# A change to a kernel

A Trainium2 kernel in raw Bass. Each change is traced through the code before it is run; then its result is given, and at the end why.

## The inputs

From the reference program:

~~~python
kernel_name = 'mk_macaron_d2_jaxref_r8_f7df9a'
~~~

The reference program's inputs, by name, type and shape:

~~~text
L0_attn_x: float32 [2, 1024, 256]
L0_attn_ln1_g: float32 [256]
L0_attn_ln1_b: float32 [256]
L0_attn_ln2_g: float32 [256]
L0_attn_ln2_b: float32 [256]
L0_attn_tm_decay: float32 [256]
L0_attn_tm_first: float32 [256]
L0_attn_tm_mk: float32 [1, 1, 256]
L0_attn_tm_mv: float32 [1, 1, 256]
L0_attn_tm_mr: float32 [1, 1, 256]
L0_attn_Wk: float32 [256, 256]
L0_attn_Wv: float32 [256, 256]
L0_attn_Wr: float32 [256, 256]
L0_attn_Wo: float32 [256, 256]
L0_attn_cm_mk: float32 [1, 1, 256]
L0_attn_cm_mr: float32 [1, 1, 256]
L0_attn_Wkey: float32 [1024, 256]
L0_attn_Wval: float32 [256, 1024]
L0_attn_Wcr: float32 [256, 256]
L0_ffn_gate_w: float32 [256, 8]
L0_ffn_w_gate: float32 [8, 256, 176]
L0_ffn_w_up: float32 [8, 256, 176]
L0_ffn_w_down: float32 [8, 176, 256]
L0_ffn_sw_gate: float32 [256, 352]
L0_ffn_sw_up: float32 [256, 352]
L0_ffn_sw_down: float32 [352, 256]
L1_attn_W_in: float32 [768, 256]
L1_attn_b_in: float32 [768]
L1_attn_W_out: float32 [256, 256]
L1_attn_b_out: float32 [256]
L1_ffn_gate_w: float32 [256, 32]
L1_ffn_wg: float32 [32, 256, 96]
L1_ffn_wu: float32 [32, 256, 96]
L1_ffn_wd: float32 [32, 96, 256]
L1_ffn_sg: float32 [256, 192]
L1_ffn_su: float32 [256, 192]
L1_ffn_sd: float32 [192, 256]
~~~

## The kernel

This version passes the check below. Parts that the changes do not touch are left out, as marked.

~~~python
import math
from contextlib import ExitStack
import concourse.bass as bass
from concourse import mybir
F32 = mybir.dt.float32
F32R = mybir.dt.float32r
I32 = mybir.dt.int32
ACT = mybir.ActivationFunctionType
ALU = mybir.AluOpType
AX = mybir.AxisListType
P = 128
D = 256
KD = D // P
BATCH, SEQ = 2, 1024
NTOK = BATCH * SEQ
BT = 512
NB = NTOK // BT
NT = BT // P
TT = NTOK // P
ST = SEQ // P
# ... lines 21 to 28 left out
        self.E, self.K, self.H, self.parts = experts, top, width, parts
# ... lines 30 to 35 left out
        self.NG = NT * top
# ... lines 37 to 39 left out
LY = [Layer(8, 2, 176, 2), Layer(32, 6, 96, 1)]
LAYER = [LY[0], LY[0], LY[1], LY[1]]
PAIR0 = [0, LY[0].PAIRS, 2 * LY[0].PAIRS, 2 * LY[0].PAIRS + LY[1].PAIRS]
GATHER0 = [0, NB * LY[0].NG, 2 * NB * LY[0].NG, 2 * NB * LY[0].NG + NB * LY[1].NG]
# ... lines 44 to 47 left out
HID = 8
# ... lines 49 to 53 left out
WCOL = {"k1": 0, "k1p": 1, "k2": 2, "q1": 3, "q1p": 4, "q2": 5, "v1": 6, "v2": 7}
# ... lines 55 to 58 left out
        self.first, self.last = c == 0, c == n - 1
        self.prods = prods
        self.H = H1 if kind == "s1" else P
def chunk_table():
    table, runs, group, prods = [], {}, [0], [0]
    def add(key, kind, f, b, n, banks):
        first = len(table)
# ... lines 66 to 85 left out
STAGES = 2 + NB
DRAIN = [ch for b in range(NB) for ch in RUN["s", 1, b][0]]
def program(nc, x_in, w0s, w0e, wsq, wa0, w1, wsh1, win, wout, gate0, gate1, vecs, rope, bcol, brow, ident_in, tri_in, cvec_in, xd, yd, out):
# ... lines 89 to 105 left out
    with ExitStack() as ctx:
# ... lines 107 to 138 left out
        mv = sb("mv", [P, TT, 2], F32)
# ... lines 140 to 143 left out
        XT = sb("XT", [P, TT, D], F32)
        xnt = sb("xnt", [P, TT, D], F32)
# ... lines 146 to 177 left out
        XA = inside("XA", [P, 2, NT, D], F32)
        kw_at = upto[0]
        KW = inside("KW", [P, KD, BT], F32)
        Tm = inside("Tm", [P, KD, BT], F32)
        SG = inside("SG", [P, KD, BT], F32)
        Hb = [inside("Hb0", [P, KD, BT + 1], F32)]
        Dl = inside("Dl", [P, KD, BT], F32)
        M = [inside(f"M{i}", [P, KD, BT], F32) for i in range(2)] + [sb("M2", [P, KD, BT], F32, xt_at)]
# ... lines 186 to 211 left out
        BCOL = inside("BCOL", [P, 8], F32)
# ... lines 213 to 236 left out
        ps = ctx.enter_context(nc.psum_tensor("ps", [P, 8, BT], F32))
        YB, A_BANK, B_BANK = 0, 4, 6
# ... lines 239 to 269 left out
        WK, WV, WR, WO, WCR = range(5)
        def col(name, k):
            return vec[:, VCOL[name] + k:VCOL[name] + k + 1]
# ... lines 273 to 278 left out
        hi_split, w_ready = sem("hi_split"), sem("w_ready")
        w0e_in, wsq_in, w1_in, sh1_in, att_in = sem("w0e_in"), sem("wsq_in"), sem("w1_in"), sem("sh1_in"), sem("att_in")
# ... lines 281 to 283 left out
        g_used, out_sent, dv = sem("g_used"), sem("out_sent"), sem("dv")
# ... lines 285 to 290 left out
        T1_NORM, T2_NORM, AT_NORM = NormSems("nt1"), NormSems("nt2"), NormSems("nat")
# ... lines 292 to 325 left out
        class Mix0Sems:
            def __init__(self):
# ... lines 328 to 343 left out
                self.xa = sem("a0_xa")
# ... lines 345 to 372 left out
        RT, CK, TL, A0, A1 = RouteSems(), ChunkSems(), TileSems(), Mix0Sems(), AttnSems()
        pieces = [(w0s[c], W0S, 2 * c * CW0, CW0) for c in range(SH0)] + [(wa0[h], WH, 2 * h * SQW, SQW) for h in range(HID)]
        SPLIT0, SPLIT1 = SH0, SH0 + HID
# ... lines 376 to 385 left out
        def _(sp):
# ... lines 387 to 398 left out
            rows, left = NTOK, LY[0].ROWS
            while left:
                n = min(rows, left)
                sp.dma_start(xd[0][LY[0].ROWS - left:LY[0].ROWS - left + n], x_in[0:n]).then_inc(filled[0], 16)
# ... lines 403 to 406 left out
            sp.dma_start(WSQ[:], wsq).then_inc(wsq_in, 16)
            def tiles(f, between=None):
                ly = LAYER[f]
                q0, q1 = PAIR0[f], PAIR0[f] + ly.PAIRS
                behind = 6 if f < 2 else 7
                def send(q):
                    sp.wait_ge(TL.y, q + 1)
                    m = ly.tiles_in(q - q0)
                    sp.dma_start(pairs_of(yd[f // 2])[q - q0][:, 0:m], yo[:, q % Y_RING, 0:m]).then_inc(TL.sent[q % Y_RING], 16)
                sp.wait_ge(scattered[f], 16 * NB * ly.NG)
                for i in range(ly.PAIRS):
                    q = PAIR0[f] + i
                    if i >= X_RING:
                        sp.wait_ge(TL.turned, q - X_RING + 1)
                    m = ly.tiles_in(i)
                    sp.dma_start(xd_in[:, q % X_RING, 0:m], pairs_of(xd[f // 2])[i][:, 0:m]).then_inc(TL.landed[q % X_RING], 16)
                    if between:
                        between(i)
                    if i >= behind:
                        send(q - behind)
                for q in range(q1 - behind, q1):
                    send(q)
            sp.wait_ge(w_ready, SPLIT0)
            tiles(0)
            sp.wait_ge(g_used, GATHER0[1])
# ... lines 432 to 461 left out
            for t in range(TT):
                sp.wait_ge(g_used, GATHER0[3] + (t + 1) * LY[1].K)
# ... lines 464 to 466 left out
        def _(pool):
            def split(i, raw, dst, start, n):
                nc.gpsimd.tensor_scalar(dst[:, start:start + n], raw, 1.0, 0.0, ALU.mult, ALU.add).then_inc(hi_split, 1)
                pool.wait_ge(hi_split, i + 1)
                nc.gpsimd.tensor_tensor(dst[:, start + n:start + 2 * n], raw, dst[:, start:start + n].bitcast(F32),
                                        ALU.subtract).then_inc(w_ready, 1)
# ... lines 473 to 481 left out
            def inverse_lead(b):
                pool.wait_ge(T1_NORM.var, b + 1)
                power(lead[:, 2:4, :].rearrange("p a t -> p (a t)"), lead[:, 0:2, :].rearrange("p a t -> p (a t)"),
                      2 * NT).then_inc(T1_NORM.inv, 1)
            def scatter_tile(f, t):
# ... lines 487 to 490 left out
                if t % NT == 0:
                    pool.wait_ge(RT.slots, NB * f + b + 1)
                    pool.wait_ge(F_NORM[f].rows, NT * (b + 1))
                for k in range(ly.K):
                    nc.gpsimd.indirect_dma_start(xd[f // 2][:, :], bass.IndirectOffsetOnAxis(ap=slot_of[:, t, k:k + 1], axis=0),
                                                 xnt[:, t, :], None).then_inc(scattered[f], 16)
# ... lines 497 to 499 left out
            def gather(f, t):
                ly = LAYER[f]
                sent_upto(pool, PAIR0[f] + ly.early[t])
                for m in range(t * ly.K, (t + 1) * ly.K):
                    _, k, n = gather_of(f, m)
                    if n >= G_RING:
                        pool.wait_ge(g_used, n - G_RING + 1)
# ... lines 507 to 514 left out
            inverse(F_NORM[0], 3)
            shared_weights(2)
            for b in range(NB):
                scatter(0, b)
            pool.wait_ge(wa_in, 16 * HID)
            for i in range(SPLIT0, SPLIT1):
# ... lines 521 to 532 stand in the diff
                if 0 <= b1 < NB:
                    pool.wait_ge(A0.aff1, b1 + 1)
                    if b1 >= 2:
                        pool.wait_ge(A0.crm, b1 - 1)
                    difference(b1, 0, A0.dl1)
                if 0 <= n < NB:
                    inverse(F_NORM[1], n)
                if 0 <= b2 < NB:
                    pool.wait_ge(A0.aff2, b2 + 1)
                    if b1 < NB:
                        pool.wait_ge(A0.mv, b1 + 1)
                    else:
                        pool.wait_ge(A0.crm, b2)
                    difference(b2, 1, A0.dl2)
                    pool.wait_ge(T2_NORM.rows, NT * (b2 + 1))
                    pool.wait_ge(A0.xa, b2 + 1)
                    nc.gpsimd.tensor_tensor(XT[:, tiles_of(b2), :], XT[:, tiles_of(b2), :], XA[:, b2 % 2], ALU.add).then_inc(A0.xx, 1)
                if b1 + 1 < NB:
                    inverse_lead(b1 + 1)
# ... lines 552 to 554 left out
            for b in range(STAGES - 4, NB):
# ... lines 556 to 579 left out
        def _(pe):
            mm = nc.tensor.matmul
            def turn(norm, b, src, bank):
                pe.wait_ge(norm.rows, NT * (b + 1))
                for k in range(KD):
                    for a in range(NT):
                        last = nc.tensor.transpose(ps[:, bank + k, a * P:(a + 1) * P], src[:, b * NT + a, k * P:(k + 1) * P], ident[:, :])
                last.then_inc(norm.turned, 1)
# ... lines 588 to 596 left out
            def rank(f, b, bank):
                E = LAYER[f].E
# ... lines 599 to 612 left out
            def gate_up(ch, ahead):
                if ch.kind == "c":
                    if ch.first:
                        pe.wait_ge(w_ready, SPLIT1)
                    pe.wait_ge(T2_NORM.lo, ch.b + 1)
                    x = OPC[ch.b % 2]
                else:
                    if ch.first:
                        pe.wait_ge(w_ready, SPLIT0 if ch.kind == "s0" else SPLIT2)
# ... lines 622 to 669 left out
            def tiles(f, beside=None, ahead=None, between=None):
# ... lines 671 to 746 left out
            def first_prepare():
# ... lines 748 to 752 left out
                def first_logits(b):
# ... lines 754 to 756 left out
                    E = LY[0].E
# ... lines 758 to 797 left out
            def route_logits(b):
                pe.wait_ge(F_NORM[2].hi, b + 1)
                E = LY[1].E
# ... lines 801 to 829 left out
            def project(b, i, src, done, ready):
                pe.wait_ge(ready, b + 1)
                for m in range(KD):
                    for k in range(KD):
                        last = mm(ps[:, A_BANK + m, :], square(i, k, m * P, P), src[:, k, :], start=(k == 0), stop=(k == KD - 1))
                last.then_inc(done, 1)
            def to_rows(b, i, src, done, ready, bank):
                pe.wait_ge(ready, b + 1)
                for a in range(NT):
                    for k in range(KD):
# ... lines 840 to 845 stand in the diff
                    gate_up(ch, taken_over(ch))
                    stream.append(ch)
# ... lines 848 to 854 stand in the diff
                    for j in range(max(8, len(chunks))):
# ... lines 856 to 865 stand in the diff
                                pe.wait_ge(A0.sr, b2)
                            turn(T2_NORM, b2, xnt, B_BANK)
                        if j == 3 and t1:
                            pe.wait_ge(A0.aff1, b1 + 1)
                            project(b1, WK, M[0], A0.pk, A0.mk)
# ... lines 871 to 875 left out
                        if j == 4 and t1:
                            pe.wait_ge(A0.kw, b1 + 1)
                            project(b1, WR, M[1], A0.pr, A0.mr)
                        if j == 5 and nn:
# ... lines 880 to 883 left out
                            else:
                                pe.wait_ge(A0.xa, NB)
                                if n > 1:
                                    pe.wait_ge(RT.score, NB + n)
                            turn(F_NORM[1], n, xnt, norm_bank(n))
                        if j == 5 and t1:
                            pe.wait_ge(A0.sg, b1 + 1)
                            project(b1, WV, M[0], A0.pv, A0.mv)
                        if j == 6 and nn:
                            logits(1, n, norm_bank(n))
                        if j == 6 and t1:
                            to_rows(b1, WO, M[1], A0.po, A0.wm, A_BANK)
# ... lines 896 to 960 left out
            def logits_of(b):
                pe.wait_ge(F_NORM[3].hi, b + 1)
                E = LY[1].E
# ... lines 964 to 977 left out
            def first_turns(i):
                if i == 44:
                    turn(AT_NORM, 0, xnt, B_BANK)
                if i == 55:
                    pe.wait_ge(AT_NORM.hi, 1)
                    turn(AT_NORM, 1, xnt, B_BANK)
            def window():
# ... lines 985 to 987 left out
                turn(AT_NORM, 2, xnt, B_BANK)
# ... lines 989 to 1000 left out
                turn(AT_NORM, 3, xnt, B_BANK)
# ... lines 1002 to 1011 left out
                for b in range(NB):
                    shared(3, b)
                pe.wait_ge(RT.slots, NB * 3 + NB)
                expert_row(3, A_BANK)
            pe.wait_ge(consts_in, 48)
# ... lines 1017 to 1023 stand in the diff
            expert_row(1, A_BANK)
            pe.wait_ge(CK.sum, GROUP["s", 1, 3] + 1)
            tiles(1, None, route_ahead, route_between)
            pe.wait_ge(TL.y, PAIR0[2])
            prepare2()
            pe.wait_ge(CK.sum, GROUP["s", 2, 3] + 1)
            tiles(2, first_turns)
            window()
            pe.wait_ge(CK.sum, GROUP["s", 3, 3] + 1)
            tiles(3)
        @block.scalar
        def _(act):
            fn = nc.scalar.activation
            def std(norm, b):
                act.wait_ge(norm.var, b + 1)
                fn(rs[:, 3, tiles_of(b)], rs[:, 0, tiles_of(b)], ACT.Sqrt).then_inc(norm.inv, 1)
            def rows(norm, b, src):
                act.wait_ge(norm.scale, b + 1)
                for a in range(NT):
                    t = b * NT + a
                    fn(xnt[:, t, :], src[:, a, :], ACT.Identity, bias=rs[:, 2, t:t + 1], scale=rs[:, 1, t:t + 1]).then_inc(norm.rows, 1)
            def high(f, b, bank):
                act.wait_ge(F_NORM[f].turned, b + 1)
                fn(XH[f, b][:, 0], ps[:, bank:bank + 2, :], ACT.Copy).then_inc(F_NORM[f].hi, 1)
            def score(f, b, bank):
                E = LAYER[f].E
                if f < 2:
                    act.wait_ge(RT.zed, NB * f + b + 1)
                    fn(sc[:, tiles_of(b), 0:E], sc[:, tiles_of(b), 0:E], ACT.Exp).then_inc(RT.score, 1)
                else:
                    act.wait_ge(RT.logits, NB * f + b + 1)
                    fn(sc[:, tiles_of(b), 0:E], ps[:, bank, 0:NT * E].rearrange("p (t e) -> p t e", t=NT), ACT.Sigmoid).then_inc(RT.score, 1)
            def silu(ch):
# ... lines 1057 to 1059 left out
                fn(S_of[ch.kind][0:ch.H, ch.i % 2, :], ps[0:ch.H, ch.bank, :], ACT.Silu).then_inc(CK.silu, 1)
            def hidden(ch):
# ... lines 1062 to 1067 left out
                fn(HL_of[ch.kind][0:ch.H, 0, ch.i % 2, :], S_of[ch.kind][0:ch.H, ch.i % 2, :], ACT.Copy).then_inc(CK.hi, 1)
# ... lines 1069 to 1075 left out
            def first_prepare():
# ... lines 1077 to 1079 left out
                def plain(b):
                    act.wait_ge(F_NORM[0].turned, b + 1)
                    fn(XP[b][:, :, :], ps[:, B_BANK:B_BANK + 2, :], ACT.Copy).then_inc(F_NORM[0].hi, 1)
                def split_high(b):
                    act.wait_ge(F_NORM[0].hi, b + 1)
                    fn(XH[0, b][:, 0], XP[b][:, :, :], ACT.Copy).then_inc(x_split, 1)
# ... lines 1086 to 1112 left out
            def route_plain(b):
                act.wait_ge(F_NORM[2].turned, b + 1)
                fn(X2[b][:, :, :], ps[:, TURN2:TURN2 + 2, :], ACT.Copy).then_inc(F_NORM[2].hi, 1)
            def route_split(b):
# ... lines 1117 to 1119 left out
                fn(XH[2, b][:, 0], X2[b][:, :, :], ACT.Copy).then_inc(x_split, 1)
# ... lines 1121 to 1128 left out
            def prepare2():
# ... lines 1130 to 1134 left out
                for c in range(SH1):
                    fn(WS1[:, 2 * c * EWS:(2 * c + 1) * EWS], stage1[:, c, :], ACT.Copy).then_inc(hi_split, 1)
# ... lines 1137 to 1148 left out
            def tiles(f, beside=None, between=None):
                ly = LAYER[f]
                q0, q1 = PAIR0[f], PAIR0[f] + ly.PAIRS
                hth = THT if f < 2 else 2
                def turned(q):
                    act.wait_ge(TL.turned, q + 1)
                    if q >= 2:
                        act.wait_ge(TL.gu, q - 1)
                    m = ly.tiles_in(q - q0)
                    fn(xT[:, q % 2, 0:m].rearrange("p a k t -> p (a k t)"), ps[:, TX, 0:m * D], ACT.Copy).then_inc(TL.xT, 1)
                def hturned(q):
                    act.wait_ge(TL.hturned, q + 1)
                    if q >= 2:
                        act.wait_ge(TL.down, q - 1)
                    n_h = ly.tiles_in(q - q0) * ly.parts * P
                    fn(hT[0:ly.part, q % 2].rearrange("p a t -> p (a t)")[:, 0:n_h], ps[0:ly.part, hth, 0:n_h], ACT.Copy).then_inc(TL.hT, 1)
                def gate(q):
                    act.wait_ge(TL.gu, q + 1)
                    if q >= 2:
                        act.wait_ge(TL.hturned, q - 1)
                    m = ly.tiles_in(q - q0)
                    bank = up_bank(f, q)
                    if f < 2:
                        src = ps[:, bank:bank + m, 0:ly.H]
                    else:
                        src = ps[:, bank, 0:2 * m * ly.H].rearrange("p (a u h) -> p a u h", a=m, u=2)[:, :, 0, :]
                    fn(hid[:, q % 2, 0:m, 0:ly.H], src, ACT.Silu).then_inc(TL.silu, 1)
                turned(q0)
                for q in range(q0, q1):
                    if q + 1 < q1:
                        turned(q + 1)
                    if f < 2:
                        if q > q0:
                            hturned(q - 1)
                        if between:
                            between(q - q0)
                        gate(q)
                    else:
                        gate(q)
                        if q > q0:
                            hturned(q - 1)
# ... lines 1190 to 1200 stand in the diff
            def affine(norm, b, which, gain, shift, bank, free, done):
                if b:
                    act.wait_ge(free, b)
                if b % 2:
                    fn(Hb[which][:, :, 0:1], Hb[which][:, :, BT:BT + 1], ACT.Copy).then_inc(A0.edge[which], 1)
                else:
                    fn(Hb[which][:, :, 0:1], zeros[:, :].unsqueeze(2), ACT.Copy).then_inc(A0.edge[which], 1)
                act.wait_ge(norm.turned, b + 1)
                act.wait_ge(A0.edge[which], b + 1)
# ... lines 1210 to 1220 stand in the diff
                    for j in range(max(8, len(chunks))):
                        if j < len(chunks):
                            silu(chunks[j])
                        if stream:
                            hidden(stream.pop(0))
                        if j < len(chunks):
                            stream.append(chunks[j])
                        if j == 0 and t2:
                            rows(T2_NORM, b2, XA[:, b2 % 2])
                        if j == 0 and 0 <= b2 - 1 < NB:
# ... lines 1231 to 1233 left out
                            fn(SR[:, (b2 - 1) % 2].rearrange("p a d -> p (a d)"), ps[:, B_BANK:B_BANK + 2, :].rearrange("p a n -> p (a n)"),
                               ACT.Tanh, scale=0.5).then_inc(A0.sr, 1)
                        if j == 1 and rr:
                            score(1, r, norm_bank(r))
                        if j == 1 and t1:
                            affine(T1_NORM, b1, 0, "ln1_g", "ln1_b", A_BANK, A0.mv, A0.aff1)
# ... lines 1240 to 1259 stand in the diff
                                act.wait_ge(CK.gu, RUN["c", b2 - 2][0][-1].i + 1)
                            fn(OPC[b2 % 2][:, 0], M[2][:, :, :], ACT.Copy).then_inc(T2_NORM.hi, 1)
                        if j == 5 and nn:
                            high(1, n, norm_bank(n))
                        if j == 7 and b1 + 1 < NB:
                            lead_rows(b1 + 1)
                for d, ch in enumerate(DRAIN):
# ... lines 1267 to 1271 left out
                    if d == 2:
                        rows(F_NORM[1], NB - 1, XT[:, tiles_of(NB - 1), :])
# ... lines 1274 to 1279 left out
            def flipped(b, bank):
# ... lines 1281 to 1283 left out
                fn(XF[:, b % 2], ps[:, bank:bank + 2, :], ACT.Copy).then_inc(AT_NORM.hi, 1)
            def first_turns(i):
                if i == 40:
                    rows(AT_NORM, 0, XT[:, tiles_of(0), :])
                if i == 46:
                    flipped(0, B_BANK)
                if i == 52:
                    rows(AT_NORM, 1, XT[:, tiles_of(1), :])
                if i == 57:
                    flipped(1, B_BANK)
            def keys(g):
                bank = lambda name: (len(SETS) * (g % 2) + SETS.index(name)) % 4
                col = lambda name: BCOL[:, WCOL[name]:WCOL[name] + 1]
# ... lines 1297 to 1299 left out
                fn(KB[:, g % 2, 1, :], ps[:, bank("k2"), :], ACT.Identity, bias=col("k2")).then_inc(A1.k2, 1)
                act.wait_ge(A1.k2, g + 1)
                act.wait_ge(A1.krot, g + 1)
                fn(SQ[:, :, :], KB[:, g % 2], ACT.Square).then_inc(A1.squares, 1)
# ... lines 1304 to 1308 left out
                fn(RN[:, :], ps[:, bank("ss"), 0:NT], ACT.Sqrt).then_inc(A1.std, 1)
                A1.ready(act, g, "q2")
                fn(QT[:, g % 2, 1, :], ps[:, bank("q2"), :], ACT.Identity, bias=col("q2")).then_inc(A1.q2, 1)
            def plain(b):
# ... lines 1313 to 1315 left out
                fn(X32[:, :, :], ps[:, B_BANK:B_BANK + 2, :], ACT.Copy).then_inc(F_NORM[3].hi, 1)
            def split_high(b):
                fn(XH[3, b][:, 0], ps[:, B_BANK:B_BANK + 2, :], ACT.Copy).then_inc(RT.zed, 1)
            def route_rows(b):
                std(F_NORM[3], b)
                rows(F_NORM[3], b, XT[:, tiles_of(b), :])
            def window():
                rows(AT_NORM, 2, XT[:, tiles_of(2), :])
# ... lines 1324 to 1328 left out
                rows(F_NORM[3], 0, XT[:, tiles_of(0), :])
# ... lines 1330 to 1333 left out
                rows(F_NORM[3], 1, XT[:, tiles_of(1), :])
                plain(1)
                split_high(1)
                rows(AT_NORM, 3, XT[:, tiles_of(3), :])
# ... lines 1338 to 1342 left out
                rows(F_NORM[3], 2, XT[:, tiles_of(2), :])
# ... lines 1344 to 1346 left out
                rows(F_NORM[3], 3, XT[:, tiles_of(3), :])
                score(3, 2, A_BANK + 1)
                plain(3)
                split_high(3)
                score(3, 3, A_BANK + 1)
                for b in range(NB):
                    shared(3, b)
# ... lines 1354 to 1360 stand in the diff
            tiles(2, first_turns)
            window()
            tiles(3)
        @block.vector
        def _(dve):
            tt, ts, stt, copy = nc.vector.tensor_tensor, nc.vector.tensor_scalar, nc.vector.scalar_tensor_tensor, nc.vector.tensor_copy
# ... lines 1367 to 1369 left out
                def do(self, ins):
                    self.n += 1
                    ins.then_inc(dv, 1)
                def sync(self):
                    dve.wait_ge(dv, self.n)
            st = Steps()
            def moments(b, src):
# ... lines 1377 to 1380 left out
                for a in range(NT):
                    last = nc.vector.bn_aggr(mv[:, b * NT + a, :], st6[:, a, :])
                st.do(last)
                st.sync()
            def stats(norm, b, src):
                moments(b, src)
                ts(rs[:, 0, tiles_of(b)], mv[:, tiles_of(b), 1], EPS, None, ALU.add).then_inc(norm.var, 1)
            def offsets(norm, b, root=False):
# ... lines 1389 to 1392 left out
                stt(rs[:, 2, tiles_of(b)], mv[:, tiles_of(b), 0], -1.0, rs[:, 1, tiles_of(b)], ALU.mult, ALU.mult).then_inc(norm.scale, 1)
            def lead_stats(b):
                if b:
                    dve.wait_ge(T1_NORM.rows, NT * b)
                moments(b, XT[:, tiles_of(b), :])
                st.do(ts(lead[:, 0, :], mv[:, tiles_of(b), 1], EPS, None, ALU.add))
                st.sync()
                st.do(nc.vector.reciprocal(lead[:, 1, :], lead[:, 0, :]))
                st.sync()
                st.do(tt(lead[:, 1, :], lead[:, 1, :], mv[:, tiles_of(b), 1], ALU.mult))
                st.sync()
                ts(lead[:, 1, :], lead[:, 1, :], EPS, None, ALU.add).then_inc(T1_NORM.var, 1)
            def lead_offsets(b):
                dve.wait_ge(T1_NORM.inv, b + 1)
                st.do(tt(lead[:, 3, :], lead[:, 3, :], lead[:, 2, :], ALU.mult))
                st.do(stt(lead[:, 4, :], mv[:, tiles_of(b), 0], -1.0, lead[:, 2, :], ALU.mult, ALU.mult))
                st.sync()
                stt(lead[:, 5, :], mv[:, tiles_of(b), 0], -1.0, lead[:, 3, :], ALU.mult, ALU.mult).then_inc(T1_NORM.scale, 1)
            def low(f, b, bank):
                dve.wait_ge(F_NORM[f].hi, b + 1)
                tt(XH[f, b][:, 1], ps[:, bank:bank + 2, :], XH[f, b][:, 0].bitcast(F32), ALU.subtract).then_inc(F_NORM[f].lo, 1)
            def zed(f, b, bank):
                E = LAYER[f].E
# ... lines 1416 to 1419 left out
                tt(sc[:, tiles_of(b), 0:E], logit, smax[:, :].unsqueeze(2).broadcast_to([P, NT, E]), ALU.subtract).then_inc(RT.zed, 1)
            def chosen(f, b):
                ly = LAYER[f]
                E, K, W8 = ly.E, ly.K, ly.E + 8
# ... lines 1424 to 1459 left out
                tt(nxt[:, 0, 0:E], f32(now[:, 0, 0:E]), couple[:, 1, 0:E], ALU.add).then_inc(RT.mask, 1)
            def slots(f, b, bank):
                ly = LAYER[f]
                E = ly.E
# ... lines 1464 to 1512 left out
                ts(slot_of[:, tiles_of(b), :], v8[:, tiles_of(b), :], -1.0, BIG, ALU.mult, ALU.add).then_inc(RT.slots, 1)
# ... lines 1514 to 1517 left out
                if b == NB - 1:
# ... lines 1519 to 1532 left out
                    ts(ecol[:, 13:14], ecol[:, 12:13], float(ly.EW), None, ALU.mult).then_inc(RT.ecol, 1)
# ... lines 1534 to 1539 left out
            def weight_pair(f, b, k):
                ly = LAYER[f]
                E, K = ly.E, ly.K
# ... lines 1543 to 1554 left out
            def prod(ch):
# ... lines 1556 to 1558 left out
                rows = S_of[ch.kind][0:ch.H, ch.i % 2, :]
                tt(rows, rows, ps[0:ch.H, ch.bank + 1, :], ALU.mult).then_inc(CK.prod, 1)
            def low_hidden(ch):
                dve.wait_ge(CK.hi, ch.i + 1)
                hl = HL_of[ch.kind]
                tt(hl[0:ch.H, 1, ch.i % 2, :], S_of[ch.kind][0:ch.H, ch.i % 2, :], hl[0:ch.H, 0, ch.i % 2, :].bitcast(F32), ALU.subtract).then_inc(CK.lo, 1)
            def finish(ch):
                rows = XT[:, tiles_of(ch.b), :].rearrange("p a d -> p (a d)")
                sums = ps[:, YB:YB + 2, :].rearrange("p a n -> p (a n)")
                dve.wait_ge(CK.down, ch.i + 1)
                if ch.kind == "c":
# ... lines 1570 to 1574 left out
                    stt(rows, gate, 0.5, rows, ALU.mult, ALU.add).then_inc(CK.sum, 1)
                else:
                    stt(rows, sums, 0.5, rows, ALU.mult, ALU.add).then_inc(CK.sum, 1)
# ... lines 1578 to 1585 left out
            def gathered(f, m):
# ... lines 1587 to 1591 left out
                if k > 0:
                    dve.wait_ge(g_used, n)
                stt(XT[:, t, :], G[:, n % G_RING, :], wt[:, t, k:k + 1], XT[:, t, :], ALU.mult, ALU.add).then_inc(g_used, 1)
            def gathered_all(f, first=0, end=None):
                for m in range(first, NB * LAYER[f].NG if end is None else end):
                    gathered(f, m)
            def tiles(f, per_pair, after, beside=None, ahead=None, between=None):
                ly = LAYER[f]
                q0, q1 = PAIR0[f], PAIR0[f] + ly.PAIRS
                lag = 1 if f < 2 else 2
                done = [0]
                def gated(q):
                    dve.wait_ge(TL.silu, q + 1)
                    m = ly.tiles_in(q - q0)
                    bank = up_bank(f, q)
                    if f < 2:
                        src = ps[:, bank:bank + m, ly.H:2 * ly.H]
                    else:
                        src = ps[:, bank, 0:2 * m * ly.H].rearrange("p (a u h) -> p a u h", a=m, u=2)[:, :, 1, :]
                    tt(hid[:, q % 2, 0:m, 0:ly.H], hid[:, q % 2, 0:m, 0:ly.H], src, ALU.mult).then_inc(TL.hid, 1)
                def rows(q):
                    dve.wait_ge(TL.down, q + 1)
                    if q >= Y_RING:
                        dve.wait_ge(TL.sent[q % Y_RING], 16 * (q // Y_RING))
                    m = ly.tiles_in(q - q0)
                    copy(yo[:, q % Y_RING, 0:m].rearrange("p a d -> p (a d)"), ps[:, down_bank(f, q), 0:m * D]).then_inc(TL.y, 1)
                for q in range(q0, q1):
                    if ahead:
                        ahead(q - q0)
                    gated(q)
                    if between:
                        between(q - q0)
                    if q >= q0 + lag:
                        rows(q - lag)
                    if f < 2 and q - q0 < NB:
                        weights(f, q - q0)
                    rounds = ly.K // 2
                    if f >= 2 and 2 <= q - q0 < 2 + NB * rounds:
                        n = q - q0 - 2
                        weight_pair(f, n // rounds, 2 * (n % rounds))
                    for _ in range(per_pair):
                        m = done[0]
                        if m < NB * ly.NG and q - q0 >= ly.early[m // ly.K] + after:
                            gathered(f, m)
                            done[0] += 1
                    if beside:
                        beside(q - q0)
                for q in range(q1 - lag, q1):
                    rows(q)
                return done[0]
            def first_prepare():
# ... lines 1643 to 1646 left out
                def split_low(b):
                    dve.wait_ge(x_split, b + 1)
                    dve.wait_ge(RT.logits, b + 1)
                    tt(XH[0, b][:, 1], XP[b][:, :, :], XH[0, b][:, 0].bitcast(F32), ALU.subtract).then_inc(F_NORM[0].lo, 1)
# ... lines 1651 to 1691 left out
            def route_stats(b):
                dve.wait_ge(g_used, GATHER0[1] + (b + 1) * LY[0].NG)
# ... lines 1694 to 1696 left out
            def route_low(b):
                dve.wait_ge(x_split, NB + b + 1)
                tt(XH[2, b][:, 1], X2[b][:, :, :], XH[2, b][:, 0].bitcast(F32), ALU.subtract).then_inc(F_NORM[2].lo, 1)
# ... lines 1700 to 1710 left out
            def prepare2(first):
                NG = LY[0].NG
                assert first == 3 * NG
                gathered_all(1, first, first + 2)
                offsets(F_NORM[2], 2, True)
                gathered_all(1, first + 2, first + 4)
                chosen(2, 2)
                gathered_all(1, first + 4, 4 * NG - 2)
                route_slots(2)
                gathered_all(1, 4 * NG - 2)
                for c in range(SH1):
                    at = 2 * c * EWS
                    dve.wait_ge(hi_split, SPLIT1 + c + 1)
                    tt(WS1[:, at + EWS:at + 2 * EWS], stage1[:, c, :], WS1[:, at:at + EWS].bitcast(F32), ALU.subtract).then_inc(w_ready, 1)
# ... lines 1725 to 1733 left out
                shared(2, 2)
                route_low(3)
                shared(2, 3)
                experts(2, A_BANK)
            def mix(dst, which, name):
# ... lines 1739 to 1744 stand in the diff
                    while len(summed) > lag:
# ... lines 1746 to 1755 stand in the diff
                    for j in range(max(8, len(chunks))):
                        if j < len(chunks):
                            prod(chunks[j])
                            stream.append(chunks[j])
                            summed.append(chunks[j])
                        if len(stream) > 1 or (stream and j >= len(chunks)):
                            low_hidden(stream.pop(0))
                        if j == 0 and t2:
                            offsets(T2_NORM, b2)
# ... lines 1765 to 1800 stand in the diff
                            slots(1, r, B_BANK + 1)
                        if j == 6 and t2:
                            dve.wait_ge(T2_NORM.hi, b2 + 1)
                            tt(OPC[b2 % 2][:, 1], M[2][:, :, :], OPC[b2 % 2][:, 0].bitcast(F32), ALU.subtract).then_inc(T2_NORM.lo, 1)
                            dve.wait_ge(T2_NORM.lo, b2 + 1)
                            mix(M[2], 1, "cm_mr").then_inc(A0.crm, 1)
                        if j == 6 and b1 + 1 < NB:
                            lead_stats(b1 + 1)
# ... lines 1809 to 1818 stand in the diff
                            stats(T2_NORM, b1, XA[:, b1 % 2])
                        finished(LAG)
                for d, ch in enumerate(DRAIN):
                    prod(ch)
                    stream.append(ch)
# ... lines 1824 to 1828 left out
                    if d == 1:
                        dve.wait_ge(CK.sum, GROUP["c", NB - 1] + 1)
                        stats(F_NORM[1], NB - 1, XT[:, tiles_of(NB - 1), :])
# ... lines 1832 to 1846 left out
            def residual(b):
                dve.wait_ge(AT_NORM.rows, NT * (b + 1))
                st.do(tt(XT[:, tiles_of(b), :], XT[:, tiles_of(b), :], xnt[:, tiles_of(b), :], ALU.add))
                st.sync()
                st.do(tt(XT[:, tiles_of(b), :], XT[:, tiles_of(b), :], BROW[:, :].unsqueeze(1).broadcast_to([P, NT, D]), ALU.add))
            def rotated(g, name, dst, done):
                bank = lambda n: (len(SETS) * (g % 2) + SETS.index(n)) % 4
                when = slice((g % 2) * BT, (g % 2 + 1) * BT)
                for part, table, tmp in ((name, COS, TA), (name + "p", SIN, TB)):
                    A1.ready(dve, g, part)
                    stt(tmp[:, :], ps[:, bank(part), :], BCOL[:, WCOL[part]:WCOL[part] + 1], table[:, when], ALU.add, ALU.mult).then_inc(A1.taken, 1)
                dve.wait_ge(A1.taken, len(TAKEN) * g + TAKEN[name + "p"])
                tt(dst, TA[:, :], TB[:, :], ALU.add).then_inc(done, 1)
                dve.wait_ge(done, g + 1)
            def key_sums(g):
# ... lines 1862 to 1868 left out
                tt(KB[:, g % 2], KB[:, g % 2], ps[:, bank, :].unsqueeze(1).broadcast_to([P, KD, BT]), ALU.mult).then_inc(A1.taken, 1)
# ... lines 1870 to 1882 left out
            def added(s, h):
                rows = XT[:, s * ST + 2 * h:s * ST + 2 * h + 2, :].rearrange("p t d -> p (t d)")
                dve.wait_ge(A1.y, 4 * s + h + 1)
                tt(rows, rows, ps[:, h, :], ALU.add).then_inc(A1.add, 1)
            def split_low(b):
                dve.wait_ge(RT.zed, NB * 2 + b + 1)
                tt(XH[3, b][:, 1], ps[:, B_BANK:B_BANK + 2, :], XH[3, b][:, 0].bitcast(F32), ALU.subtract).then_inc(F_NORM[3].lo, 1)
# ... lines 1890 to 1892 left out
            def first_turns(i):
                NG = LY[1].NG
                if i in (35, 47, 59):
                    b = (i - 35) // 12
                    dve.wait_ge(g_used, GATHER0[2] + (b + 1) * NG)
# ... lines 1898 to 1905 left out
            def window(first):
                f = 3
                NG = LY[1].NG
# ... lines 1909 to 1923 left out
                dve.wait_ge(g_used, GATHER0[2] + 4 * NG)
# ... lines 1925 to 1951 left out
                for h in range(ST // 2):
                    added(1, h)
                    if h % 2:
                        b = 2 + h // 2
                        dve.wait_ge(A1.add, 5 + h)
                        stats(F_NORM[f], b, XT[:, tiles_of(b), :])
# ... lines 1958 to 1979 left out
            for l in range(2):
                st.do(copy(gsplit[l][:, 0], graw[l][:, :, :]))
            st.sync()
            for l in range(2):
                st.do(tt(gsplit[l][:, 1], graw[l][:, :, :], gsplit[l][:, 0].bitcast(F32), ALU.subtract))
# ... lines 1985 to 1992 stand in the diff
            prepare2(m)
            m = tiles(2, 2, 5, first_turns)
            window(m)
            m = tiles(3, 2, 5)
            gathered_all(3, m)
# ... lines 1998 to 2004 left out
def expert_table(gate, up, down, ly):
    import numpy as np
    E, H = ly.E, ly.H
# ... lines 2008 to 2010 left out
def kernel(**inputs):
# ... lines 2012 to 2019 left out
    sg, su, sd = padded(f0("sw_gate"), 1, n), padded(f0("sw_up"), 1, n), padded(f0("sw_down"), 0, n)
    cut = lambda c: slice(c * P, (c + 1) * P)
    w0s = np.ascontiguousarray(np.stack([np.concatenate([by_k(sg[:, cut(c)]), by_k(su[:, cut(c)]), sd[cut(c)]], axis=1) for c in range(SH0)]))
    w0e = np.ascontiguousarray(expert_table(f0("w_gate"), f0("w_up"), f0("w_down"), LY[0]).transpose(1, 0, 2))
    routed = expert_table(f1("wg"), f1("wu"), f1("wd"), LY[1])
    E1, EW1 = LY[1].E, LY[1].EW
# ... lines 2026 to 2032 left out
    first, second = np.arange(P), P + np.arange(P)
# ... lines 2034 to 2061 left out
~~~

## The check

Each version is built for the chip and then run in the instruction-level simulator with its race detector on. The run must end, and the outputs must be finite and agree with the reference within bounds. A version can fail by a data race, a semaphore race, a deadlock, NaN or inf, wrong values, a read of memory that it has not written, or a refusal by the build. The simulator fills memory that was never written with NaN and refuses most reads of bytes that still belong to an earlier tile.

## Change 1, to the kernel above

~~~diff
--- before.py
+++ after.py
@@ -521,12 +521,18 @@
                 _, dst, start, n = pieces[i]
                 split(i, raw_wa[i - SPLIT0][:, :], dst, start, n)
             pool.wait_ge(w_ready, SPLIT1)
+            def difference(b, which, done):
+                nc.gpsimd.tensor_tensor(Dl[:, :, :], Hb[which][:, :, 1:BT + 1], Hb[which][:, :, 0:BT], ALU.subtract).then_inc(done, 1)
             for t in range(TT):
                 gather(0, t)
-            inverse_lead(0)
-            def difference(b, which, done):
-                nc.gpsimd.tensor_tensor(Dl[:, :, :], Hb[which][:, :, 1:BT + 1], Hb[which][:, :, 0:BT], ALU.subtract).then_inc(done, 1)
-            for s in range(STAGES):
+                if t == 4:
+                    inverse_lead(0)
+                if t == 7:
+                    pool.wait_ge(A0.aff1, 1)
+                    difference(0, 0, A0.dl1)
+                if t == 9:
+                    inverse_lead(1)
+            for s in range(1, STAGES):
                 b1, b2, n, r = s, s - 1, s - 3, s - 4
                 if 0 <= b2 < NB:
                     inverse(T2_NORM, b2)
@@ -840,6 +846,20 @@
                         last = mm(ps[:, bank + a // 2, (a % 2) * D:(a % 2 + 1) * D], src[:, k, a * P:(a + 1) * P], square(i, k, 0, D),
                                   start=(k == 0), stop=(k == KD - 1))
                 last.then_inc(done, 1)
+            def lead_in(i):
+                if i == 15:
+                    pe.wait_ge(wsq_in, 16)
+                    turn(T1_NORM, 0, xnt, A_BANK)
+                if i == 18:
+                    pe.wait_ge(A0.aff1, 1)
+                    project(0, WK, M[0], A0.pk, A0.mk)
+                if i == 19:
+                    pe.wait_ge(A0.kw, 1)
+                    project(0, WR, M[1], A0.pr, A0.mr)
+            def lead_out():
+                pe.wait_ge(A0.sg, 1)
+                project(0, WV, M[0], A0.pv, A0.mv)
+                to_rows(0, WO, M[1], A0.po, A0.wm, A_BANK)
             def mixing():
                 stream = []
                 def step(ch):
@@ -848,7 +868,7 @@
                 def lagging(lag):
                     while len(stream) > lag:
                         down(stream.pop(0))
-                for s in range(STAGES):
+                for s in range(1, STAGES):
                     b1, b2, n, r = s, s - 1, s - 3, s - 4
                     chunks = stage_chunks(s)
                     t1, t2, nn, rr = b1 < NB, 0 <= b2 < NB, 0 <= n < NB, 0 <= r < NB
@@ -856,10 +876,7 @@
                         if j < len(chunks):
                             step(chunks[j])
                         if j == 0 and t1:
-                            if b1 == 0:
-                                pe.wait_ge(wsq_in, 16)
-                            else:
-                                pe.wait_ge(A0.xa, b1)
+                            pe.wait_ge(A0.xa, b1)
                             turn(T1_NORM, b1, xnt, A_BANK)
                         if j == 1 and t2:
                             if b2 > 0:
@@ -1017,7 +1034,8 @@
             pe.wait_ge(consts_ready, 1)
             first_prepare()
             pe.wait_ge(CK.sum, GROUP["s", 0, 3] + 1)
-            tiles(0)
+            tiles(0, None, lead_in)
+            lead_out()
             pe.wait_ge(TL.y, PAIR0[1])
             mixing()
             pe.wait_ge(RT.slots, NB + NB)
@@ -1190,11 +1208,11 @@
                     if beside:
                         beside(q - q0)
                 hturned(q1 - 1)
-            def lead_rows(b):
+            def lead_rows(b, first=0, end=NT):
                 act.wait_ge(T1_NORM.scale, b + 1)
                 if b >= 2:
                     act.wait_ge(A0.xx, b - 1)
-                for a in range(NT):
+                for a in range(first, end):
                     t = b * NT + a
                     fn(XA[:, b % 2, a, :], XT[:, t, :], ACT.Identity, bias=lead[:, 4, a:a + 1], scale=lead[:, 2, a:a + 1])
                     fn(xnt[:, t, :], XT[:, t, :], ACT.Identity, bias=lead[:, 5, a:a + 1], scale=lead[:, 3, a:a + 1]).then_inc(T1_NORM.rows, 1)
@@ -1210,11 +1228,33 @@
                 for k in range(KD):
                     last = fn(Hb[which][:, k, 1:BT + 1], ps[:, bank + k, :], ACT.Identity, bias=col(shift, k), scale=col(gain, k))
                 last.then_inc(done, 1)
+            def first_values(b1):
+                act.wait_ge(A0.pk, b1 + 1)
+                if b1:
+                    act.wait_ge(A0.wm, b1)
+                for k in range(KD):
+                    last = fn(KW[:, k, :], ps[:, A_BANK + k, :], ACT.Identity, bias=col("tm_first", k))
+                last.then_inc(A0.kw, 1)
+            def powers(b1):
+                act.wait_ge(A0.pr, b1 + 1)
+                fn(SG[:, :, :], ps[:, A_BANK:A_BANK + 2, :], ACT.Tanh, scale=0.5).then_inc(A0.sg, 1)
+                act.wait_ge(A0.narg, b1 + 1)
+                fn(KW[:, :, :], Tm[:, :, :], ACT.Exp, scale=-1.0)
+                fn(Tm[:, :, :], Tm[:, :, :], ACT.Exp).then_inc(A0.ex, 1)
+            def lead_in(i):
+                if i in (13, 14):
+                    lead_rows(0, 2 * (i - 13), 2 * (i - 12))
+                if i == 15:
+                    affine(T1_NORM, 0, 0, "ln1_g", "ln1_b", A_BANK, A0.mv, A0.aff1)
+                if i == 18:
+                    first_values(0)
+            def lead_out():
+                powers(0)
+                lead_rows(1)
             def mixing():
                 stream = []
                 sent_upto(act, PAIR0[1])
-                lead_rows(0)
-                for s in range(STAGES):
+                for s in range(1, STAGES):
                     b1, b2, n, r = s, s - 1, s - 3, s - 4
                     chunks = stage_chunks(s)
                     t1, t2, nn, rr = b1 < NB, 0 <= b2 < NB, 0 <= n < NB, 0 <= r < NB
@@ -1240,20 +1280,11 @@
                         if j == 2 and t2:
                             affine(T2_NORM, b2, 1, "ln2_g", "ln2_b", B_BANK, A0.crm, A0.aff2)
                         if j == 3 and t1:
-                            act.wait_ge(A0.pk, b1 + 1)
-                            if b1:
-                                act.wait_ge(A0.wm, b1)
-                            for k in range(KD):
-                                last = fn(KW[:, k, :], ps[:, A_BANK + k, :], ACT.Identity, bias=col("tm_first", k))
-                            last.then_inc(A0.kw, 1)
+                            first_values(b1)
                         if j == 3 and nn:
                             rows(F_NORM[1], n, XT[:, tiles_of(n), :])
                         if j == 4 and t1:
-                            act.wait_ge(A0.pr, b1 + 1)
-                            fn(SG[:, :, :], ps[:, A_BANK:A_BANK + 2, :], ACT.Tanh, scale=0.5).then_inc(A0.sg, 1)
-                            act.wait_ge(A0.narg, b1 + 1)
-                            fn(KW[:, :, :], Tm[:, :, :], ACT.Exp, scale=-1.0)
-                            fn(Tm[:, :, :], Tm[:, :, :], ACT.Exp).then_inc(A0.ex, 1)
+                            powers(b1)
                         if j == 5 and t2:
                             act.wait_ge(A0.ckm, b2 + 1)
                             if b2 >= 2:
@@ -1354,7 +1385,8 @@
             act.wait_ge(consts_ready, 1)
             first_prepare()
             act.wait_ge(w_ready, SPLIT0 + 1)
-            tiles(0)
+            tiles(0, lead_in)
+            lead_out()
             mixing()
             tiles(1, route_beside, route_between)
             prepare2()
@@ -1739,6 +1771,58 @@
                 for k in range(KD):
                     last = stt(dst[:, k, :], Dl[:, k, :], col(name, k), Hb[which][:, k, 0:BT], ALU.mult, ALU.add)
                 return last
+            def keys_and_gates(b1):
+                dve.wait_ge(A0.dl1, b1 + 1)
+                if b1:
+                    dve.wait_ge(A0.pv, b1)
+                mix(M[0], 0, "tm_mk").then_inc(A0.mk, 1)
+                if b1:
+                    dve.wait_ge(A0.po, b1)
+                mix(M[1], 0, "tm_mr").then_inc(A0.mr, 1)
+            def values(b1):
+                dve.wait_ge(A0.pk, b1 + 1)
+                mix(M[0], 0, "tm_mv").then_inc(A0.mv, 1)
+            def exponents(b1):
+                dve.wait_ge(A0.kw, b1 + 1)
+                stt(Tm[:, :, :], KW[:, :, :], -1e38, KW[:, :, :], ALU.max, ALU.subtract).then_inc(A0.narg, 1)
+            def weighed(b1):
+                dve.wait_ge(A0.pv, b1 + 1)
+                dve.wait_ge(A0.ex, b1 + 1)
+                st.do(tt(KW[:, :, :], KW[:, :, :], ps[:, A_BANK:A_BANK + 2, :], ALU.mult))
+                st.sync()
+                st.do(tt(KW[:, :, :], KW[:, :, :], Tm[:, :, :], ALU.mult))
+                st.sync()
+                dve.wait_ge(A0.pr, b1 + 1)
+                stt(M[1][:, :, :], SG[:, :, :], 1.0, KW[:, :, :], ALU.add, ALU.mult).then_inc(A0.wm, 1)
+            def attended(b1):
+                rows = XA[:, b1 % 2].rearrange("p a d -> p (a d)")
+                dve.wait_ge(A0.po, b1 + 1)
+                stt(rows, ps[:, A_BANK:A_BANK + 2, :].rearrange("p a n -> p (a n)"), 0.5, rows, ALU.mult, ALU.add).then_inc(A0.xa, 1)
+                dve.wait_ge(A0.xa, b1 + 1)
+            def lead_in(i):
+                if i == 11:
+                    dve.wait_ge(g_used, GATHER0[0] + LY[0].NG)
+                    lead_stats(0)
+                if i == 12:
+                    lead_offsets(0)
+                if i == 16:
+                    dve.wait_ge(w_ready, SPLIT1)
+                    keys_and_gates(0)
+                if i == 17:
+                    dve.wait_ge(g_used, GATHER0[0] + 2 * LY[0].NG)
+                    lead_stats(1)
+                if i == 18:
+                    values(0)
+                if i == 19:
+                    exponents(0)
+                    lead_offsets(1)
+            def lead_out(m):
+                last = GATHER0[1] - LY[0].K
+                gathered_all(0, m, last)
+                weighed(0)
+                gathered_all(0, last)
+                attended(0)
+                stats(T2_NORM, 0, XA[:, 0])
             def mixing():
                 stream, summed = [], []
                 def finished(lag):
@@ -1746,10 +1830,7 @@
                         ch = summed.pop(0)
                         if ch.last:
                             finish(ch)
-                dve.wait_ge(w_ready, SPLIT1)
-                lead_stats(0)
-                lead_offsets(0)
-                for s in range(STAGES):
+                for s in range(1, STAGES):
                     b1, b2, n, r = s, s - 1, s - 3, s - 4
                     chunks = stage_chunks(s)
                     t1, t2, nn, rr = b1 < NB, 0 <= b2 < NB, 0 <= n < NB, 0 <= r < NB
@@ -1765,36 +1846,21 @@
                         if j == 3 and rr:
                             chosen(1, r)
                         if j == 2 and t1:
-                            dve.wait_ge(A0.dl1, b1 + 1)
-                            if b1:
-                                dve.wait_ge(A0.pv, b1)
-                            mix(M[0], 0, "tm_mk").then_inc(A0.mk, 1)
-                            if b1:
-                                dve.wait_ge(A0.po, b1)
-                            mix(M[1], 0, "tm_mr").then_inc(A0.mr, 1)
+                            keys_and_gates(b1)
                         if j == 2 and nn:
                             dve.wait_ge(CK.sum, GROUP["c", n] + 1)
                             stats(F_NORM[1], n, XT[:, tiles_of(n), :])
                             offsets(F_NORM[1], n)
                         if j == 3 and t1:
-                            dve.wait_ge(A0.pk, b1 + 1)
-                            mix(M[0], 0, "tm_mv").then_inc(A0.mv, 1)
-                            dve.wait_ge(A0.kw, b1 + 1)
-                            stt(Tm[:, :, :], KW[:, :, :], -1e38, KW[:, :, :], ALU.max, ALU.subtract).then_inc(A0.narg, 1)
+                            values(b1)
+                            exponents(b1)
                         if j == 5 and t2:
                             dve.wait_ge(A0.dl2, b2 + 1)
                             if b2:
                                 dve.wait_ge(A0.psr, b2)
                             mix(M[2], 1, "cm_mk").then_inc(A0.ckm, 1)
                         if j == 5 and t1:
-                            dve.wait_ge(A0.pv, b1 + 1)
-                            dve.wait_ge(A0.ex, b1 + 1)
-                            st.do(tt(KW[:, :, :], KW[:, :, :], ps[:, A_BANK:A_BANK + 2, :], ALU.mult))
-                            st.sync()
-                            st.do(tt(KW[:, :, :], KW[:, :, :], Tm[:, :, :], ALU.mult))
-                            st.sync()
-                            dve.wait_ge(A0.pr, b1 + 1)
-                            stt(M[1][:, :, :], SG[:, :, :], 1.0, KW[:, :, :], ALU.add, ALU.mult).then_inc(A0.wm, 1)
+                            weighed(b1)
                         if j == 5 and nn:
                             low(1, n, norm_bank(n))
                         if j == 6 and rr:
@@ -1809,10 +1875,7 @@
                         if j == 6 and nn:
                             zed(1, n, norm_bank(n))
                         if j == 7 and t1:
-                            rows = XA[:, b1 % 2].rearrange("p a d -> p (a d)")
-                            dve.wait_ge(A0.po, b1 + 1)
-                            stt(rows, ps[:, A_BANK:A_BANK + 2, :].rearrange("p a n -> p (a n)"), 0.5, rows, ALU.mult, ALU.add).then_inc(A0.xa, 1)
-                            dve.wait_ge(A0.xa, b1 + 1)
+                            attended(b1)
                         if j == 7 and b1 + 1 < NB:
                             lead_offsets(b1 + 1)
                         if j == 7 and t1:
@@ -1985,8 +2048,7 @@
             copy(tri[:, :], val[:, 2:6, :].rearrange("p a e -> p (a e)")).then_inc(consts_ready, 1)
             dve.wait_ge(consts_in, 48)
             first_prepare()
-            m = tiles(0, 2, 3)
-            gathered_all(0, m)
+            lead_out(tiles(0, 2, 3, lead_in))
             dve.wait_ge(g_used, GATHER0[1])
             mixing()
             m = tiles(1, 2, 3, route_beside, route_ahead, route_between)
~~~

### Trace

**Step 1, hunks in order.**
- Pool: `difference` moves above the gathers. `inverse_lead(0)`, `difference(0, 0, A0.dl1)` and `inverse_lead(1)` go behind gathers 4, 7 and 9, and the stage loop starts at 1. Touches `lead`, `Hb[0]`, `Dl`, `A0.aff1`, `T1_NORM.inv`.
- PE: new `lead_in` (15, 18, 19) and `lead_out`, on banks 4 and 5. The loop starts at 1, the `wsq_in` wait moves, and `tiles(0, None, lead_in)` is called.
- ACT: `lead_rows` takes a range. `first_values` and `powers` are factored out. `lead_in` runs at 13, 14, 15, 18. `lead_out` stands before `sent_upto(act, PAIR0[1])`.
- DVE: stage bodies become functions. `lead_in` runs at 11, 12, 16 to 19. `lead_out` replaces `gathered_all(0, m)`. `w_ready` is now waited at 16.

**Step 2, hook binding.** PE `tiles(f, beside=None, ahead=None, ...)` gets `lead_in` as `ahead`. ACT `tiles(f, beside=None, ...)` gets it as `beside`, called after `gate(q)`. DVE `tiles(f, per_pair, after, beside=None, ...)` gets it as `beside`, after the gathers of that pair. Arguments match. The place of `ahead` in the PE loop is left out.

**Step 3, is stage 0 fully reproduced?** At s=0, b2=-1, n=-3 and r=-4, so only `t1` and `b1+1` bodies run. These were: turn, affine, difference, mixes, K, values, exponents, R, powers, V, weighed, O, attended, T2 stats, and block 1's lead stats, inverse, offsets and rows. Each reappears once. Chunk work is keyed to `GROUP["c", n]` being ready at n=s-3, so stage 0 should hold no chunk. The body of `stage_chunks` is left out.

**Step 4, can DVE wait on itself for ever at 11?** `dve.wait_ge(g_used, 8)` is met only by DVE's own `gathered`. It runs two per pair once `q - q0 >= early[m // K] + 3`. The `early` line is left out. Eight gathers by q=11 need tiles 0 to 3 admitted at 8, 9, 10, 11, that is, `early` of at most 5, 6, 7, 8. A page-by-arrival bound fits this exactly: 2(t+1) full tiles plus 7 partial ones give t+5 pairs, and t=15 gives 20 pairs. That bound is an inference. Under it the count reaches 8 in trip 11, before `beside`. By trip 15 it is 16, so the wait at 17 passes. Trip 19 exists with 20 pairs.

**Step 5, the cycle through Pool and SP.** DVE at 12 waits for `T1_NORM.inv` 1. Pool gives it after `gather(4)`, which needs pairs 0 to 8 sent (early 9). SP sends pair 8 in trip 14, after the load gated by `TL.turned >= 15 - X_RING`. PE has turned at least 14 pairs while DVE stands after `gated(12)`, and `TL.y` is already 12. So this resolves.

At 19, `lead_offsets(1)` needs `gather(9)`, early 14. `rows(18)` is done by then, so `TL.y` is 19 and pair 13 can be sent. Only `early[9] == 20` would lock, which the inferred bound excludes.

Pool's wait on `A0.aff1` after gather 7 needs ACT 15, which needs PE's turn at 15, which needs ACT 13 and 14, which need DVE 12. No link comes back to a gather after 7.

**Step 6, PE against ACT.** At `ahead(15)` PE waits for four row increments. ACT trips 13 and 14 give them: `2 * (i - 13), 2 * (i - 12)` is 0..2 and 2..4. ACT trip 14 needs pair 15 turned, `gu` 15 and `hturned` 14, which PE issues in trip 14 or earlier if `ahead` does not divide them.

At 18 PE waits `aff1` and `mk` (DVE 16). At 19 it waits `kw` (ACT 18, which needs `pk` from PE 18) and `mr` (DVE 16). DVE 19 first needs `gated(19)`, after PE passes 19; PE needs nothing from DVE 19. The chain runs forward.

**Step 7, the tail.** ACT `powers(0)` needs `pr` (PE 19) and `narg` (DVE 19). PE's V waits for `sg`, and `to_rows` for `wm`. DVE first gathers up to 30: about 24 are done inside the loop, and the rest need pairs through 19, whose `rows` ran at the end of `tiles`. Then `weighed` takes `pv` and `ex`. The last two gathers precede `attended`. Pool, after gather 15, enters s=1 and finds T2's `var` from `stats(T2_NORM, 0, XA[:, 0])`. No circle.

**Step 8, bank reuse inside the chain.** Turn into 4 and 5 is read by `affine`; `pe.wait_ge(A0.aff1, 1)` guards K. K's result is read by `first_values`; `kw` guards R. R's result is read by Tanh; `sg` guards V. V's result is read in `weighed`; `wm`, later on the same queue, guards O. The PSUM page says any two engines on one bank and quadrant collide, so these guards matter, and each is on the reader's completion.

**Step 9, do the pair loops use banks 4 and 5?** `up_bank`, `TX`, `THT` and `down_bank` for f<2 are left out. The route hooks in `tiles(1)` transpose into `TURN2:TURN2 + 2`, so two banks are spare for f<2. That they are `A_BANK` is not printed. This remains the main open risk.

**Step 10, SBUF overlays.** The old DVE wait on `w_ready` covered `XA` and `Hb` through `T1_NORM.scale`. Now `lead_rows(0)` follows `lead_stats(0)`, which follows gathers that Pool issued only after its own `pool.wait_ge(w_ready, SPLIT1)`. The order survives transitively, and the moved wait at 16 covers `M`.

ACT's `sent_upto` formerly preceded every write of `XA`, `Hb[0]`, `KW` and `SG`; now it follows their first ones. If one of these lay over `yo`, it would race. They come from `inside`, while `Hb` has only `Hb0` there and `M2` is at `xt_at`. The wait can thus serve the later-placed buffers first used from stage 1. Their addresses are left out, so no overlap is shown.

**Step 11, `xnt`, `XT`, `lead`.** `xnt` was the scatter source. SP waits `scattered[f]` in full before the first load, and ACT reaches trip 13 only through those loads. `XT` block 0 is read after `g_used` 8; later gathers write other tiles. `lead_stats(1)` waits `T1_NORM.rows` 4 before it rewrites `lead`, and `inverse_lead(1)` follows its `var`. `WSQ` is guarded by `wsq_in` at 15. `M[0]` is remixed after `pk`, `Tm` after `kw`.

**Step 12, weighing.** The printed waits form a forward order with every count reachable, and the trip numbers 11, 17 and 19 agree with the inferred `early`. No printed line shows a fault. The riskiest new access is the transpose into banks 4 and 5 during `tiles(0)`: its readers are closed by `pe.wait_ge(A0.aff1, 1)`, but its disjointness from the pair banks rests on left-out lines. The forecast is a pass. A bank conflict or a `yo` overlay race ranks next, then a lock at trip 11.

Verdict before the run: it passes the check (chance of passing: 69 in 100).

### Result

The version passed the check. It also gave the right result on a Trainium2 chip.

## Why change 1 passed

A near version failed with a data race:

~~~text
RaceCondition: Single-core race (core 0)
READ(XT_86) without proper synchronization with prior op WRITE(XT_86) which is DVE instruction #353, but this READ is only synchronized with DVE instructions through #352.
[cut]
~~~

From that version to this one:

~~~diff
--- before.py
+++ after.py
@@ -1802,4 +1802,5 @@
             def lead_in(i):
                 if i == 11:
+                    dve.wait_ge(g_used, GATHER0[0] + LY[0].NG)
                     lead_stats(0)
                 if i == 12:
@@ -1809,4 +1810,5 @@
                     keys_and_gates(0)
                 if i == 17:
+                    dve.wait_ge(g_used, GATHER0[0] + 2 * LY[0].NG)
                     lead_stats(1)
                 if i == 18:
~~~

The easiest place to break is the same-engine read in `lead_in`. `gathered` updates `XT` on the Vector engine with `.then_inc(g_used, 1)`, and `lead_stats` then reads `XT` on the same queue. The VectorE page gives the rule: program order and the DRAIN do not make a same-engine read-after-write safe; a wait on the producer's increment does.

Inside `gathered`, `dve.wait_ge(g_used, n)` stands only under `if k > 0` and covers the updates before the current one, so the newest stays uncovered. Before the change, `dve.wait_ge(g_used, GATHER0[1])` ahead of `mixing()` covered all 32. Moving `lead_stats` into the pair loop leaves that wait behind, and `dve.wait_ge(g_used, GATHER0[0] + LY[0].NG)`, value 8, replaces it.

The near version lacks this wait and its partner at 17. Its message fits: a read of `XT_86` ordered only through DVE #352, while the write is #353, one instruction later. The message does not name the trip. It is likely trip 11: if `early[t]` is t+5, gathers 6 and 7 run in that trip just before `lead_stats(0)`. By the same count block 1's last update is in trip 15, and gather 17 in trip 16 waits for 17, so the second wait would be redundant there. Adding only one of them was not run.

The trace in hindsight. Step 11 decided it, but only in part: "`XT` block 0 is read after `g_used` 8". Step 4 treated that wait as a lock risk, and no step stated that DVE's own newest write needs it.

Step 7 is false in "the rest need pairs through 19": gathers below 30 end at tile 14, whose inferred `early` is 19, so pairs through 18; only the last two gathers need pair 19.

Steps 4, 5 and 7 rest on the inferred `early`, steps 9 and 10 on left-out banks and addresses. For this build the pass settles the doubts about a lock, a clash on `A_BANK` and an overlay with `yo`. The chip run shows a right result; it does not prove each order.

To carry over. When a Vector-engine read is moved in among the same engine's updates of that buffer, check that a wait or an explicit drain that covers the newest update of the bytes it reads moves with it, since queue order does not cover it.
